# A change to a kernel

A Trainium2 kernel in raw Bass. Each change is traced through the code before it is run; then its result is given, and at the end why.

## The inputs

The reference program's inputs, by name, type and shape:

~~~text
L0_attn_x: float32 [4, 512, 256]
L0_attn_norm1_w: float32 [256]
L0_attn_wq: float32 [256, 128]
L0_attn_wk: float32 [256, 128]
L0_attn_wv: float32 [256, 256]
L0_attn_w_ig: float32 [256, 8]
L0_attn_b_ig: float32 [8]
L0_attn_w_fg: float32 [256, 8]
L0_attn_b_fg: float32 [8]
L0_attn_w_og: float32 [256, 256]
L0_attn_mh_w: float32 [256]
L0_attn_w_out: float32 [256, 256]
L0_attn_norm2_w: float32 [256]
L0_attn_w_gate: float32 [256, 1024]
L0_attn_w_up: float32 [256, 1024]
L0_attn_w_down: float32 [1024, 256]
L0_ffn_Wg: float32 [704, 256]
L0_ffn_Wu: float32 [704, 256]
L0_ffn_Wd: float32 [256, 704]
L0_ffn_Wr: float32 [8, 256]
L0_ffn_Ag: float32 [8, 16, 256]
L0_ffn_Bg: float32 [8, 704, 16]
L0_ffn_Au: float32 [8, 16, 256]
L0_ffn_Bu: float32 [8, 704, 16]
L0_ffn_Ad: float32 [8, 16, 704]
L0_ffn_Bd: float32 [8, 256, 16]
L1_attn_weight_qkv: float32 [768, 256]
L1_attn_weight_out: float32 [256, 256]
L1_ffn_w_gate: float32 [256, 1024]
L1_ffn_w_up: float32 [256, 1024]
L1_ffn_w_down: float32 [1024, 256]
~~~

## The kernel

This version passes the check below. Parts that the changes do not touch are left out, as marked.

~~~python
import concourse.bass as bass
from concourse import mybir
from contextlib import ExitStack
fp32 = mybir.dt.float32
fp32r = mybir.dt.float32r
ALU = mybir.AluOpType
ACT = mybir.ActivationFunctionType
AX = mybir.AxisListType
ds = bass.ds
P = 128
B, S, D = 4, 512, 256
C = S // P
KD = D // P
# ... lines 14 to 19 left out
H = 8
DQ, DV = P // H, D // H
# ... lines 22 to 27 left out
KB = 1024
class Signal:
    def __init__(self, sem, per, credit=0):
        self.sem, self.per, self.credit = sem, per, credit
    def at(self, turn, k):
        return turn * self.per + (k + self.credit)
class Steps:
    def __init__(self, sem, turn, per):
        self.sem, self.turn, self.per, self.n = sem, turn, per, 0
    def one(self):
        self.n += 1
        return 1
# ... lines 40 to 45 left out
        self.sem = sem
    def at(self, turn):
        return turn * 4 + 4
class Shared:
    pass
class Map:
    def __init__(self, nc, at):
        self.nc, self.at = nc, at
# ... lines 54 to 61 left out
    def pair(self, name, shape):
        return self(name + "_hi", shape, fp32r), self(name + "_lo", shape, fp32r)
# ... lines 64 to 72 left out
class Fetch:
    def __init__(self, sems, tag, groups):
        self.groups = groups
        self.sems = [sems(f"{tag}_loaded{n}") for n in range(len(groups))]
    def issue(self, eng, numbers):
        for n in numbers:
            for dst, src in self.groups[n]:
                eng.dma_start(dst, src).then_inc(self.sems[n], 16)
# ... lines 81 to 84 left out
        self.hi, self.lo, self.raw, self.turned, self.rows, self.group = hi, lo, raw, turned, rows, group
class Weights:
    def __init__(self, nc, sems, tag, banks, ident, fetch, presets, pieces):
        self.nc, self.banks, self.ident, self.fetch, self.presets, self.pieces = nc, banks, ident, fetch, presets, pieces
        self.turns = [n for n, p in enumerate(pieces) if p.turned]
        self.high, self.low = sems(f"{tag}_high"), sems(f"{tag}_low")
        self.turned = sems(f"{tag}_turned") if self.turns else None
        self.blank = sems(f"{tag}_blank") if presets else None
# ... lines 93 to 107 left out
    def turn(self, pe, late=0):
        seen = -1
        for k, n in enumerate(self.turns):
            if self.pieces[n].group != seen:
                seen = self.pieces[n].group
                pe.wait_ge(self.fetch.sems[seen], self.fetch.full(seen))
# ... lines 114 to 116 left out
            for x in self.pieces[n].turned:
                rows, cols = x.shape[0], x.shape[1]
# ... lines 119 to 122 left out
    def split_high(self, act, first=0, end=None):
        if self.presets:
            act.wait_ge(self.blank, len(self.presets))
        for n in range(self.all)[first:end]:
# ... lines 127 to 129 left out
            elif n == 0 or self.pieces[n - 1].turned or self.pieces[n - 1].group != p.group:
                act.wait_ge(self.fetch.sems[p.group], self.fetch.full(p.group))
            self.nc.scalar.activation(p.hi, self.source(n), ACT.Copy).then_inc(self.high, 1)
# ... lines 133 to 137 left out
def program(nc, x_in, norm1_w, wq, wk, wv, w_ig, b_ig, w_fg, b_fg, w_og, mh_w, w_out, norm2_w, w_gate, w_up,
            w_down, Wg, Wu, Wd, Wr, Ag, Bg, Au, Bu, Ad, Bd, wqkv, wo1, w1_gate, w1_up, w1_down, out):
    ctx = ExitStack()
    with ctx:
        def sems(name):
# ... lines 143 to 149 stand in the diff
        head_mask = keep("head_mask", [P, H])
        head_spread = keep("head_spread", [H, P])
        expert_rank = keep("expert_rank", [P, C * E])
        ones_row = keep("ones_row", [H, S])
# ... lines 154 to 159 left out
        scale_y = keep("scale_y", [P, B * C])
        res = keep("res", [P, B * C, D])
        xn = keep("xn", [P, B * C, D])
        W0 = -(-keep.at // KB) * KB
        x_tiles = x_in.rearrange("b (c p) d -> p (b c) d", p=P)
        for_ffn = ffn_fetch(nc, sems, Wg, Wu, Wd, Wr, Ag, Bg, Au, Bu, Ad, Bd)
        const_ready, x_loaded = sems("const_ready"), sems("x_loaded")
        block = nc.Block()
        with block:
# ... lines 169 to 186 left out
            def _(pool):
                steps = Steps(const_ready, 0, 0)
                nc.gpsimd.memset(ident[:, :], 0.0).then_inc(steps.sem, steps.one())
                nc.gpsimd.memset(head_mask[:, :], 1.0).then_inc(steps.sem, steps.one())
# ... lines 191 to 194 left out
                for e in range(E):
                    nc.gpsimd.memset(expert_rank[:, e::E], float(E - e)).then_inc(steps.sem, steps.one())
# ... lines 197 to 201 left out
                nc.gpsimd.affine_select(out=head_mask[:, :], in_=head_mask[:, :], compare_op=ALU.is_ge, fill=0.0,
                                              base=0, pattern=[[-DQ, H]], channel_multiplier=1).then_inc(steps.sem, steps.one())
                nc.gpsimd.affine_select(out=head_spread[:, :], in_=head_spread[:, :], compare_op=ALU.is_ge,
                                              fill=0.0, base=0, pattern=[[1, P]], channel_multiplier=-DQ).then_inc(steps.sem, steps.one())
                pool.wait_ge(steps.sem, steps.done())
                nc.gpsimd.affine_select(out=head_mask[:, :], in_=head_mask[:, :], compare_op=ALU.is_ge, fill=0.0,
                                              base=DQ - 1, pattern=[[DQ, H]], channel_multiplier=-1).then_inc(steps.sem, steps.one())
                nc.gpsimd.affine_select(out=head_spread[:, :], in_=head_spread[:, :], compare_op=ALU.is_ge,
                                              fill=0.0, base=DQ - 1, pattern=[[-1, P]], channel_multiplier=DQ).then_inc(steps.sem, steps.one())
# ... lines 211 to 214 left out
                                        op0=ALU.mult)
        g = Shared()
# ... lines 217 to 223 stand in the diff
        for_layer1 = layer1_fetch(nc, sems, wqkv, wo1, w1_gate, w1_up, w1_down)
        ffn_phase(nc, g, for_ffn, for_mlstm[-1])
# ... lines 226 to 228 left out
def moments(nc, v, st, mv, t):
    nc.vector.tensor_tensor(out=t[0][:, :], in0=st[:, :, 1], in1=st[:, :, 4], op=ALU.add).then_inc(v.sem, v.one())
    nc.vector.tensor_tensor(out=t[1][:, :], in0=st[:, :, 1], in1=st[:, :, 4], op=ALU.subtract).then_inc(v.sem, v.one())
    nc.vector.tensor_tensor(out=t[2][:, :], in0=st[:, :, 2], in1=st[:, :, 5], op=ALU.add).then_inc(v.sem, v.one())
# ... lines 233 to 236 left out
    nc.vector.scalar_tensor_tensor(out=mv[:, :, 1], in0=t[2][:, :], scalar=1.0 / D, in1=t[3][:, :], op0=ALU.mult, op1=ALU.add).then_inc(v.sem, v.one())
    nc.vector.wait_ge(v.sem, v.done())
class Hidden:
    def __init__(self, nc, g, name, units, ring, m):
        assert units % ring == 0 and units % 2 == 0
        self.nc, self.units, self.slots = nc, units, ring
        self.gate_up = g.counted(name + "_gate_up", units)
        self.silu = g.counted(name + "_silu", units)
# ... lines 245 to 257 left out
    def act_hi(self, act, i, u):
        act.wait_ge(self.hidden.sem, self.hidden.at(i, u + 1))
        act.wait_ge(self.down.sem, self.down.at(i, u + 1 - self.slots))
        self.nc.scalar.activation(self.unit(u)[0][:, :], self.h[u % 2][:, :], ACT.Copy).then_inc(self.hi.sem, 1)
# ... lines 262 to 270 left out
def expand(ap, n):
    return ap.unsqueeze(len(ap.shape)).to_broadcast(list(ap.shape) + [n])
def top(nc, size):
    return Map(nc, (nc.sbuf_top - size) // 32 * 32)
def ffn_fetch(nc, sems, Wg, Wu, Wd, Wr, Ag, Bg, Au, Bu, Ad, Bd):
    r = top(nc, 4 * (2 * FB * (D + ER) + 3 * D + F + KD * (ER + F)))
# ... lines 277 to 281 left out
    groups = []
    for dst, src in ((rg, Wg), (ru, Wu)):
        groups.append([(dst[:, 0:FB - 1, :], src[0:whole, :].rearrange("(b p) d -> p b d", p=P)), (dst[0:FT, FB - 1, :], src[whole:F, :])])
    groups.append([(rag[:, :], Ag.rearrange("e r d -> (e r) d")), (rau[:, :], Au.rearrange("e r d -> (e r) d")),
                   (rad[:, :], Ad.rearrange("e r f -> (e r) f")), (rd[:, :, :], Wd.rearrange("(k p) f -> p k f", p=P)), (rr[:, :], Wr)])
    for dst, src in ((rbg, Bg), (rbu, Bu)):
# ... lines 288 to 290 left out
            group.append((dst[0:n, b, :].rearrange("p (e r) -> p e r", r=RK), src[:, b * P:b * P + n, :].rearrange("e p r -> p e r")))
        groups.append(group)
# ... lines 293 to 303 stand in the diff
    r = top(nc, 4 * (KD * 2 * FF + NF * D))
    rgu, rd = r("p_rgu", [P, KD, 2, FF]), r("p_rd", [P, NF, D])
    rows = lambda w: w.rearrange("(k p) n -> p k n", p=P)
    groups = [[(rgu[:, :, 0, :], rows(w_gate)), (rgu[:, :, 1, :], rows(w_up)), (rd[:, :, :], rows(w_down))]]
    return rgu, rd, Fetch(sems, "mlp", groups)
def layer1_fetch(nc, sems, wqkv, wo1, w1_gate, w1_up, w1_down):
    GP = 4
    NG = NF // GP
    r = top(nc, 4 * (3 * D // P * D + KD * D + KD * 2 * FF + NF * D))
    rq, ro = r("l_rq", [P, 3 * D // P, D]), r("l_ro", [P, KD, D])
    rgu, rd = r("l_rgu", [P, KD, 2, FF]), r("l_rd", [P, NG, GP, D])
    rows = lambda w: w.rearrange("(k p) n -> p k n", p=P)
    groups = [[(rq[:, :, :], rows(wqkv)), (ro[:, :, :], rows(wo1)), (rgu[:, :, 0, :], rows(w1_gate)), (rgu[:, :, 1, :], rows(w1_up)),
               (rd[:, :, :, :], w1_down.rearrange("(c p j) n -> p c j n", p=P, j=GP))]]
    return rq, ro, rgu, rd, Fetch(sems, "l", groups)
def ffn_phase(nc, g, raws, after):
    bank, ident = g.bank, g.ident
    m = Map(nc, g.W0)
    wgu = m.pair("wgu", [P, KD, 2, FP])
    wb = m.pair("wb", [P, 2, FP])
# ... lines 324 to 335 left out
    for n, raw in ((0, rg), (1, ru)):
        for k in range(KD):
            cols = slice(k * P, (k + 1) * P)
# ... lines 339 to 357 left out
    splitting = Weights(nc, g.sems, "ffn_w", bank, ident, fetch, presets, pieces)
# ... lines 359 to 375 left out
    sg = g.counted
# ... lines 377 to 382 left out
    NPRE, NBODY = 35, 3
    pre_sem, dve_sem = g.sems("f_pre"), g.sems("f_dve")
# ... lines 385 to 390 left out
    with block:
# ... lines 392 to 396 left out
        def _(pe):
            pe.sem_inc(hid.down.sem, hid.down.credit)
            def units(i, u):
                b, t = order[u]
                pe.wait_ge(hid.hidden.sem, hid.hidden.at(i, u - 1))
                for n, o in ((0, gate(u)), (1, up(u))):
                    cols = slice(b * P, (b + 1) * P)
# ... lines 404 to 548 left out
        def _(dve):
# ... lines 550 to 554 left out
            def statistics(i, w):
# ... lines 556 to 559 left out
                nc.vector.tensor_scalar(out=vv[:, :], in0=mv[:, :, 1], scalar1=1e-5, scalar2=None, op0=ALU.add).then_inc(stats.sem, 1)
            def norm(i, w, first=False):
# ... lines 562 to 574 left out
                nc.vector.tensor_scalar(out=msq[:, :], in0=tiny[1][:, :], scalar1=1e-6, scalar2=None, op0=ALU.add).then_inc(stats.sem, 1)
            def low_x(i):
                for k in range(KD):
                    dve.wait_ge(xT_hi.sem, xT_hi.at(i, k + 1))
                    nc.vector.tensor_tensor(out=xT[1][:, k, :], in0=bank[k][:, :], in1=f32(xT[0][:, k, :]), op=ALU.subtract).then_inc(xT_lo.sem, 1)
# ... lines 580 to 582 left out
            def router_centred(i, w):
# ... lines 584 to 586 left out
                nc.vector.tensor_tensor(out=per_token(small[0]), in0=lgv, in1=expand(tiny[0][:, :], E), op=ALU.subtract).then_inc(centred.sem, 1)
            def router(i, w):
                dve.wait_ge(exped.sem, exped.at(i, 1))
                nc.vector.tensor_reduce(out=tiny[1][:, :], in_=per_token(small[1]), op=ALU.add, axis=AX.X).then_inc(w.sem, w.one())
# ... lines 591 to 593 left out
                nc.vector.tensor_tensor(out=per_token(small[2]), in0=per_token(small[1]), in1=expand(tiny[2][:, :], E), op=ALU.mult).then_inc(w.sem, w.one())
                dve.wait_ge(w.sem, w.done())
                def largest(src, one_hot, n):
                    nc.vector.tensor_reduce(out=tiny[n][:, :], in_=per_token(src), op=ALU.max, axis=AX.X).then_inc(w.sem, w.one())
                    dve.wait_ge(w.sem, w.done())
                    nc.vector.tensor_tensor(out=per_token(small[3]), in0=per_token(src), in1=expand(tiny[n][:, :], E), op=ALU.is_equal).then_inc(w.sem, w.one())
# ... lines 600 to 604 left out
                    nc.vector.tensor_tensor(out=per_token(one_hot), in0=per_token(small[4]), in1=expand(tiny[n + 1][:, :], E), op=ALU.is_equal).then_inc(w.sem, w.one())
                    dve.wait_ge(w.sem, w.done())
                largest(small[2], small[5], 3)
                nc.vector.scalar_tensor_tensor(out=small[0][:, :], in0=small[5][:, :], scalar=-4.0, in1=small[2][:, :], op0=ALU.mult, op1=ALU.add).then_inc(w.sem, w.one())
# ... lines 609 to 617 left out
                for n in range(4):
                    nc.vector.tensor_copy(selx[:, n, :].rearrange("p (x r) -> p x r", r=RK), expand(sel[:, n, :], RK)).then_inc(spread.sem, 1)
            def body(i, following):
                v = Steps(dve_sem, i, NBODY)
                w = Steps(pre_sem, following, NPRE)
# ... lines 623 to 637 left out
                nc.vector.tensor_tensor(out=zt[0][:, :], in0=zt[0][:, :], in1=zt[1][:, :], op=ALU.add).then_inc(zsum.sem, 1)
# ... lines 639 to 656 left out
            w = Steps(pre_sem, 0, NPRE)
# ... lines 658 to 667 left out
            body(B - 1, None)
def mlstm_phase(nc, g, raws, after):
    bank, ident = g.bank, g.ident
# ... lines 671 to 680 stand in the diff
    pairw = [m(f"m_pairw{n}", [P, H, P]) for n in range(2)]
    ga = m("m_ga", [P, 3, C, H])
    ga_flat = ga[:, :, :, :].rearrange("p a c h -> p (a c h)")
    presets = [(f32(wg[t][:, :, :, :]), 0.0) for t in (0, 1)] + [(v1[:, :, :], 1.0), (gr[:, :], 0.0), (ga_flat, 0.0)]
    rp, rgt, ro, fetch = raws
    pieces = [Piece(wp[0][:, k, :], wp[1][:, k, :], raw=rp[:, k, :]) for k in range(KD)]
    pieces += [Piece(wg[0][:, k, :, 0:H], wg[1][:, k, :, 0:H], raw=rgt[:, k, :, :]) for k in range(KD)]
    pieces += [Piece(wo[0][:, :, :], wo[1][:, :, :], raw=ro[:, :, :])]
    splitting = Weights(nc, g.sems, "mlstm_w", bank, ident, fetch, presets, pieces)
    ys = m("m_ys", [P, C, D])
    yT = m.pair("m_yT", [P, KD, S])
# ... lines 692 to 698 stand in the diff
    hh, sq = m("m_hh", [P, C, D]), m("m_sq", [P, C, D])
    hT = m.pair("m_hT", [P, KD, S])
    row = [m(f"m_row{n}", [H, S]) for n in range(9)]
    tg = m("m_tg", [P, C, QUADS[2] + H])
    ea = m("m_ea", [P, 3, C, H])
    gend, dec, dexp = m("m_gend", [P, C]), m("m_dec", [P, C - 1]), m("m_dexp", [P, C - 1])
    state, part = m("m_state", [P, VW]), m("m_part", [P, VW])
    den = [m(f"m_den{n}", [P, C * H]) for n in range(7)]
# ... lines 707 to 728 stand in the diff
    per_head = lambda ap: ap.rearrange("p (h e) -> p h e", e=V1)
    block = nc.Block()
    with block:
        @block.sync
        def _(sp):
            sp.wait_ge(splitting.low, splitting.all)
            after.issue(sp, range(len(after.groups)))
            with sp.Fori(0, B) as i:
# ... lines 737 to 740 left out
                src = scratch[ds(i, 1), :, :].rearrange("o h s -> o (h s)").to_broadcast([P, H * S])
                sp.dma_start(Gb[:, :, :].rearrange("p h s -> p (h s)"), src).then_inc(spread.sem, 16)
        @block.tensor
        def _(pe):
            def turn_y(i):
                pe.wait_ge(y_ready.sem, y_ready.at(i, 1))
                for k in range(KD):
                    for c in range(C):
                        last = nc.tensor.transpose(bank[k][:, c * P:(c + 1) * P], ys[:, c, k * P:(k + 1) * P], ident[:, :])
                    last.then_inc(yT_t.sem, 1)
            def project(i):
                pe.wait_ge(yT_lo.sem, yT_lo.at(i, KD))
                for n in range(2):
# ... lines 754 to 760 stand in the diff
                for c in range(C):
                    if c >= 2:
                        pe.wait_ge(kv_in.sem, kv_in.at(i, 2 * (c - 1)))
                    for k in range(KD):
                        last = product(nc, kv_bank[c % 2][:, 0:NKV], cut(yT, a, k, slice(c * P, (c + 1) * P)),
# ... lines 766 to 771 stand in the diff
                            last = product(nc, og_bank[n][:, c % 2 * D:(c % 2 + 1) * D], cut(yT, a, k, slice(c * P, (c + 1) * P)),
                                           cut(wp, a, k, Oc), k == 0 and c % 2 == 0, k == KD - 1)
                    last.then_inc(og.sem, 1)
            def turn_gates(i):
# ... lines 776 to 778 left out
                    n = QUADS[2] + H
                    last = nc.tensor.transpose(tg_bank[:, c * P:c * P + n], gr[:, c * P:(c + 1) * P], ident[0:n, 0:n])
# ... lines 781 to 797 stand in the diff
                for c in range(C):
                    cols = slice(c * P, (c + 1) * P)
                    if c:
                        pe.wait_ge(state_ready.sem, state_ready.at(i, c))
                        nc.tensor.matmul(inter_bank[:, 0:VW], qs[:, cols], state[:, :], start=True, stop=True).then_inc(inter.sem, 1)
                    if c < C - 1:
                        pe.wait_ge(ktil_ready.sem, ktil_ready.at(i, 1))
                        nc.tensor.matmul(local_bank[:, 0:VW], ktil[:, c, :], v1[:, c, :], start=True, stop=True).then_inc(local.sem, 1)
                    pe.wait_ge(PT_ready.sem, PT_ready.at(i, c + 1))
# ... lines 807 to 810 left out
                    for h in range(H):
                        last = nc.tensor.matmul(intra_bank[c % 2][:, h * V1:(h + 1) * V1], PT[c % 2][:, h, :],
# ... lines 813 to 820 left out
            def project_out(i):
                pe.wait_ge(hT_lo.sem, hT_lo.at(i, KD))
                for c in range(C):
                    for k in range(KD):
                        last = product(nc, out_bank[c // 2][:, c % 2 * D:(c % 2 + 1) * D], cut(hT, a, k, slice(c * P, (c + 1) * P)),
                                       cut(wo, a, k), k == 0 and c % 2 == 0, k == KD - 1)
                last.then_inc(x1_ready.sem, 1)
            def body(i, following):
                attend(i)
                if following is not None:
                    turn_y(following)
                    pe.wait_ge(tot_ready.sem, tot_ready.at(i, C))
                    project(following)
                    pe.wait_ge(tanhed.sem, tanhed.at(following, 2))
# ... lines 835 to 841 stand in the diff
                if following is not None:
                    turn_gates(following)
# ... lines 844 to 852 left out
        def _(act):
            def high_y(i):
                for k in range(KD):
                    act.wait_ge(yT_t.sem, yT_t.at(i, k + 1))
                    nc.scalar.activation(yT[0][:, k, :], bank[k][:, :], ACT.Copy, scale=g.norm1_col[:, k:k + 1]).then_inc(yT_hi.sem, 1)
            def gates_start(i):
                for n in range(2):
                    act.wait_ge(gates.sem, gates.at(i, n + 1))
                    nc.scalar.activation(row[n][:, :], gate_bank[n][0:H, :], ACT.Tanh, bias=g.gate_bias15[:, n:n + 1], scale=1.0 / CAP).then_inc(tanhed.sem, 1)
                act.wait_ge(tanhed.sem, tanhed.at(i, 2))
                nc.scalar.activation(row[2][:, :], row[1][:, :], ACT.Exp, scale=-CAP).then_inc(u_ready.sem, 1)
            def log_sigmoid(i):
                act.wait_ge(y1_ready.sem, y1_ready.at(i, 1))
                nc.scalar.activation(row[4][:, :], row[3][:, :], ACT.Ln).then_inc(ln_ready.sem, 1)
                act.wait_ge(ln_ready.sem, ln_ready.at(i, 1))
# ... lines 868 to 876 stand in the diff
                    nc.scalar.activation(ktok[:, c, :], kv_bank[c % 2][:, Kc], ACT.Copy).then_inc(kv_in.sem, 1)
                    nc.scalar.activation(per_head(v1[:, c, :])[:, :, 0:DV],
                                                  kv_bank[c % 2][:, Vc].rearrange("p (h e) -> p h e", e=DV), ACT.Copy).then_inc(kv_in.sem, 1)
            def copy_G(i):
                act.wait_ge(rows_ready.sem, rows_ready.at(i, 1))
                nc.scalar.activation(gr[QUADS[1]:QUADS[1] + H, :], row[7][:, :], ACT.Copy).then_inc(G_copied.sem, 1)
            def output_gate(i):
                for n in range(2):
                    act.wait_ge(og.sem, og.at(i, n + 1))
                    nc.scalar.activation(sig[:, 2 * n:2 * n + 2, :].rearrange("p c d -> p (c d)"), og_bank[n][:, :], ACT.Sigmoid).then_inc(og_in.sem, 1)
            def scales(i):
                act.wait_ge(tg_ready.sem, tg_ready.at(i, 1))
                nc.scalar.activation(tg[:, :, :], tg_bank[:, :].rearrange("p (c s) -> p c s", c=C)[:, :, 0:QUADS[2] + H], ACT.Copy).then_inc(tg_in.sem, 1)
                act.wait_ge(gend_ready.sem, gend_ready.at(i, 1))
                nc.scalar.activation(gend[:, :], gend_bank[:, 0:C], ACT.Copy).then_inc(tg_in.sem, 1)
# ... lines 892 to 895 left out
            def weights(i):
                for c in range(C):
# ... lines 898 to 909 stand in the diff
                act.wait_ge(rs0.sem, rs0.at(i, 1))
                nc.scalar.activation(den[4][:, :], den[3][:, :], ACT.Exp, scale=-0.5).then_inc(rs0.sem, 1)
            def high_h(i):
                for k in range(KD):
                    act.wait_ge(hT_t.sem, hT_t.at(i, k + 1))
                    nc.scalar.activation(hT[0][:, k, :], hT_bank[k][:, :], ACT.Copy, scale=g.mh_col[:, k:k + 1]).then_inc(hT_hi.sem, 1)
# ... lines 916 to 943 left out
        @block.gpsimd
        def _(pool):
# ... lines 946 to 964 stand in the diff
                pool.wait_ge(ea_ready.sem, ea_ready.at(i, 1))
                nc.gpsimd.tensor_tensor(
                    out=ktil[:, :, :].rearrange("p c (h d) -> p (c h) d", d=DQ), in0=ktok[:, :, :].rearrange("p c (h d) -> p (c h) d", d=DQ),
                    in1=expand(ea[:, 0, :, :].rearrange("p c h -> p (c h)"), DQ), op=ALU.mult).then_inc(ktil_ready.sem, 1)
                differ(1)
                for c in (2, 3):
                    pool.wait_ge(PT_ready.sem, PT_ready.at(i, c - 1))
                    differ(c)
        @block.vector
        def _(dve):
            per = lambda t: t[:, :, :].rearrange("p c (h d) -> p (c h) d", d=DV)
            th = tot[:, :, :].rearrange("p c (h e) -> p (c h) e", e=V1)
            def scale_x(i, w):
                for c in range(C):
                    last = nc.vector.tensor_scalar(out=ys[:, c, :], in0=g.xnf[:, ds((i * C + c) * D, D)],
                                                   scalar1=g.scale_y[:, ds(i * C + c, 1)], scalar2=None, op0=ALU.mult)
# ... lines 981 to 983 left out
            def low_y(i):
                for k in range(KD):
# ... lines 986 to 991 stand in the diff
                dve.wait_ge(y1_ready.sem, y1_ready.at(i, 1))
                nc.vector.scalar_tensor_tensor(out=row[6][:, :], in0=row[3][:, :], scalar=1.0, in1=row[2][:, :], op0=ALU.subtract, op1=ALU.subtract).then_inc(w.sem, w.one())
            def gate_rows(i, w):
# ... lines 995 to 1000 left out
                nc.vector.tensor_tensor_scan(out=row[8][:, :], data0=g.ones_row[:, :], data1=row[6][:, :], initial=0.0, op0=ALU.mult, op1=ALU.add).then_inc(w.sem, w.one())
                dve.wait_ge(w.sem, w.done())
                nc.vector.scalar_tensor_tensor(out=gr[0:H, :], in0=row[0][:, :], scalar=CAP, in1=row[8][:, :], op0=ALU.mult, op1=ALU.add).then_inc(w.sem, w.one())
# ... lines 1004 to 1007 left out
            def scales(i, w):
                dve.wait_ge(tg_in.sem, tg_in.at(i, 2))
# ... lines 1010 to 1015 left out
            def attend(i, v):
                def add_up(c):
# ... lines 1018 to 1020 left out
                    else:
                        dve.wait_ge(v.sem, v.done())
                        nc.vector.tensor_tensor(out=tot[:, c, :], in0=intra_bank[c % 2][:, 0:VW], in1=tot[:, c, :], op=ALU.add).then_inc(tot_ready.sem, 1)
                dve.wait_ge(dexp_ready.sem, dexp_ready.at(i, 1))
                for c in range(C):
                    dve.wait_ge(scores.sem, scores.at(i, c + 1))
# ... lines 1027 to 1039 stand in the diff
                        nc.vector.tensor_tensor(out=per_head(tot[:, c, :]), in0=per_head(inter_bank[:, 0:VW]),
                                                  in1=expand(ea[:, 1, c, :], V1), op=ALU.mult).then_inc(v.sem, v.one())
                    if c < C - 1:
                        dve.wait_ge(local.sem, local.at(i, c + 1))
                        dst = state if c == 0 else part
                        last = nc.vector.tensor_tensor(out=per_head(dst[:, :]), in0=per_head(local_bank[:, 0:VW]),
                                                       in1=expand(g.head_mask[:, :], V1), op=ALU.mult)
                        if c == 0:
                            last.then_inc(state_ready.sem, 1)
                        else:
                            last.then_inc(v.sem, v.one())
                            dve.wait_ge(v.sem, v.done())
                            nc.vector.scalar_tensor_tensor(out=state[:, :], in0=state[:, :], scalar=dexp[:, c - 1:c],
                                                                          in1=part[:, :], op0=ALU.mult, op1=ALU.add).then_inc(state_ready.sem, 1)
                add_up(C - 1)
            def divide(i, v):
# ... lines 1056 to 1062 left out
                nc.vector.tensor_tensor(out=per(hh), in0=th[:, :, 0:DV], in1=expand(den[0][:, :], DV), op=ALU.mult).then_inc(v.sem, v.one())
                dve.wait_ge(v.sem, v.done())
            def mean_square(i, v):
                nc.vector.tensor_tensor(out=per(sq), in0=per(hh), in1=per(hh), op=ALU.mult).then_inc(v.sem, v.one())
                dve.wait_ge(v.sem, v.done())
                nc.vector.tensor_reduce(out=den[1][:, :], in_=per(sq), op=ALU.add, axis=AX.X).then_inc(v.sem, v.one())
                dve.wait_ge(v.sem, v.done())
                nc.vector.tensor_scalar(out=den[2][:, :], in0=den[1][:, :], scalar1=1.0 / DV, scalar2=1e-6, op0=ALU.mult, op1=ALU.add).then_inc(ms_ready.sem, 1)
            def norm(i, v):
# ... lines 1072 to 1076 left out
                nc.vector.tensor_scalar(out=den[5][:, :], in0=den[6][:, :], scalar1=-0.5, scalar2=1.5, op0=ALU.mult, op1=ALU.add).then_inc(v.sem, v.one())
# ... lines 1078 to 1080 left out
                nc.vector.tensor_tensor(out=per(sq), in0=per(hh), in1=expand(den[6][:, :], DV), op=ALU.mult).then_inc(v.sem, v.one())
# ... lines 1082 to 1088 left out
            def add(i, v):
                dve.wait_ge(x1_ready.sem, x1_ready.at(i, 1))
                for n in range(2):
                    at = g.xnf[:, ds(i * C * D + n * 2 * D, 2 * D)]
                    last = nc.vector.tensor_tensor(out=at, in0=out_bank[n][:, :], in1=at, op=ALU.add)
                    last.then_inc(v.sem, v.one())
            def body(i, following):
                v = Steps(dve_sem, i, NBODY)
                if following is None:
# ... lines 1098 to 1102 left out
                    add(i, v)
                    v.close("mlstm body")
                    return
                w = Steps(pre_sem, following, NPRE)
                scale_x(following, w)
                attend(i, v)
                low_y(following)
                divide(i, v)
# ... lines 1111 to 1116 stand in the diff
                scales(following, w)
                v.close("mlstm body")
                w.close("mlstm pre")
            w = Steps(pre_sem, 0, NPRE)
            scale_x(0, w)
            splitting.split_low(dve)
# ... lines 1123 to 1128 stand in the diff
            body(B - 1, None)
def mlp_phase(nc, g, raws, after):
    bank, ident = g.bank, g.ident
    a = slice(None)
    m = Map(nc, g.W0)
    wgu = m.pair("p_wgu", [P, KD, 2, FF])
    wd = m.pair("p_wd", [P, NF, D])
# ... lines 1136 to 1138 left out
    splitting = Weights(nc, g.sems, "mlp_w", bank, ident, fetch, [], pieces)
    junk, ys = m("p_junk", [P, D]), m("p_ys", [P, C, D])
    sq, ms, rs = m("p_sq", [P, C]), m("p_ms", [P, C]), m("p_rs", [P, C])
    yT = m.pair("p_yT", [P, KD, S])
    hid = Hidden(nc, g, "p", NF, 4, m)
    sg = g.counted
    squared, ms_ready, powed, y_ready = sg("p_sq", C), sg("p_ms", 1), sg("p_pow", 1), sg("p_y", 1)
    yT_t, yT_hi, yT_lo, added, acc_free = sg("p_yTt", KD), sg("p_yThi", KD), sg("p_yTlo", KD), sg("p_added", 1), sg("p_acc", 1, 1)
    norm_sem, sum_sem = g.sems("p_norm"), g.sems("p_sum")
    acc = [bank[6], bank[7]]
# ... lines 1149 to 1151 left out
    with block:
# ... lines 1153 to 1195 left out
        def _(act):
# ... lines 1197 to 1203 left out
            def high_y(i, first=False):
                if not first:
                    act.wait_ge(hid.gate_up.sem, hid.gate_up.at(i, 0))
                for k in range(KD):
                    act.wait_ge(yT_t.sem, yT_t.at(i, k + 1))
                    nc.scalar.activation(yT[0][:, k, :], turn_bank[k][:, :], ACT.Copy, scale=g.norm2_col[:, k:k + 1]).then_inc(yT_hi.sem, 1)
# ... lines 1210 to 1227 left out
        def _(pool):
            with pool.Fori(0, B) as i:
# ... lines 1230 to 1232 left out
                nc.gpsimd.tensor_tensor(out=at, in0=at, in1=g.xnf[:, ds(i * C * D, C * D)], op=ALU.add).then_inc(added.sem, 1)
# ... lines 1234 to 1280 left out
def layer1_phase(nc, g, raws, out):
    bank, ident = g.bank, g.ident
    a = slice(None)
    bf16 = mybir.dt.bfloat16
    L = B
# ... lines 1286 to 1292 left out
    rq, ro, rgu, rd, fetch = raws
    pieces = []
    for k in range(KD):
        cols = slice(k * P, (k + 1) * P)
# ... lines 1297 to 1326 left out
    sg = g.counted
    stats, powed, x_ready = sg("l_stats", 1), sg("l_pow", 1), sg("l_x", 1)
    xT_t, xT_hi, xT_lo = sg("l_xTt", 2), sg("l_xThi", 2), sg("l_xTlo", 2)
    qkv, qk_in, v_in = sg("l_qkv", L), sg("l_qkin", 2 * L), sg("l_vin", L)
# ... lines 1331 to 1337 left out
    NPRE, NBODY = 13, 10
# ... lines 1339 to 1344 left out
    with block:
# ... lines 1346 to 1536 left out
        def _(dve):
# ... lines 1538 to 1558 left out
            def body(i, following):
                v = Steps(dve_sem, i, NBODY)
                w = Steps(pre_sem, following, NPRE)
# ... lines 1562 to 1564 left out
                def reduce_scores(l):
                    dve.wait_ge(prods.sem, prods.at(i, l + 1))
                    nc.vector.tensor_reduce(out=sc[:, l, 0:l + 1, :].rearrange("p m h -> p (m h)"),
                                                       in_=prod[l % 2][:, 0:(l + 1) * D].rearrange("p (x d) -> p x d", d=DH1), op=ALU.add, axis=AX.X).then_inc(reduced.sem, 1)
# ... lines 1569 to 1605 left out
                nc.vector.tensor_reduce(out=sm[:, :, :], in_=by_head(e3), op=ALU.add, axis=AX.X).then_inc(v.sem, v.one())
# ... lines 1607 to 1628 left out
                for l in range(L):
                    dve.wait_ge(weighted.sem, weighted.at(i, l + 1))
                    nc.vector.tensor_reduce(out=o[:, l, :], in_=prod[l % 2][:, 0:(l + 1) * D].rearrange("p (m e) -> p e m", e=D),
                                                      op=ALU.add, axis=AX.X).then_inc(summed.sem, 1)
# ... lines 1633 to 1640 left out
                for n in range(2):
                    at = res4[:, 2 * n:2 * n + 2, ds(i, 1), :].rearrange("p l c d -> p l (c d)")
                    last = nc.vector.tensor_tensor(out=at, in0=acc[n][:, :].rearrange("p (l d) -> p l d", d=D), in1=at, op=ALU.add)
# ... lines 1644 to 1649 left out
            w = Steps(pre_sem, 0, NPRE)
# ... lines 1651 to 1657 left out
            body(C - 1, None)
NAMES = ["L0_attn_x", "L0_attn_norm1_w", "L0_attn_wq", "L0_attn_wk", "L0_attn_wv", "L0_attn_w_ig", "L0_attn_b_ig",
         "L0_attn_w_fg", "L0_attn_b_fg", "L0_attn_w_og", "L0_attn_mh_w", "L0_attn_w_out", "L0_attn_norm2_w",
# ... lines 1661 to 1666 stand in the diff
    from concourse.bass_utils import run_bass_kernel_spmd as _run
    nc = _bacc.Bacc("TRN2", target_bir_lowering=False, num_devices=1)
# ... lines 1669 to 1674 stand in the diff
    program(nc, *args, out)
    return _run(nc, [arrays], core_ids=[0]).results[0]["out_x"]
~~~

## The check

Each version is built for the chip and then run in the instruction-level simulator with its race detector on. The run must end, and the outputs must be finite and agree with the reference within bounds. A version can fail by a data race, a semaphore race, a deadlock, NaN or inf, wrong values, a read of memory that it has not written, or a refusal by the build. The simulator fills memory that was never written with NaN and refuses most reads of bytes that still belong to an earlier tile. The race detector takes semaphore waits and drains, with what follows from them, as order. Queue order serves between TensorE's matmuls and transposes, except in the row-tile case below; on another engine it does not order a compute instruction's write after an earlier compute instruction's read, whatever the distance. It also counts as data races, when nothing orders them, two engines on one PSUM bank and 32-partition quadrant, reads included; two matmuls from different row tiles of one tiling mode into one bank and quadrant; and two Pool instructions in which different Q7 cores both read or both write the same 16 partitions, the cores being counted from each operand's start partition. A wait on an engine's compute instruction covers its earlier compute instructions. Most reads of SBUF or PSUM bytes last written under another tensor's name are refused, padding included.

## Change 1, to the kernel above

~~~diff
--- before.py
+++ after.py
@@ -143,7 +143,8 @@
             return ctx.enter_context(nc.semaphore(name))
         def counted(name, per, credit=0):
             return Signal(sems(name), per, credit)
-        bank = [ctx.enter_context(nc.psum_tensor(f"bank{n}", [P, 512], fp32)) for n in range(8)]
+        psum = ctx.enter_context(nc.psum_tensor("bank", [P, 8, 512], fp32))
+        bank = [psum[:, n, :] for n in range(8)]
         keep = Map(nc, -(-nc.sbuf_base // KB) * KB)
         ident = keep("ident", [P, P])
         minus_half = keep("minus_half", [P, 16])
@@ -217,7 +218,7 @@
         g.ident, g.causal, g.head_mask, g.head_spread = ident, causal, head_mask, head_spread
         g.minus_half, g.expert_rank, g.ones_row = minus_half, expert_rank, ones_row
         g.norm1_col, g.norm2_col, g.mh_col, g.gate_bias15 = norm1_col, norm2_col, mh_col, gate_bias15
-        g.scale_y, g.bank, g.W0, g.sems, g.counted = scale_y, bank, W0, sems, counted
+        g.scale_y, g.bank, g.psum, g.W0, g.sems, g.counted = scale_y, bank, psum, W0, sems, counted
         g.res, g.xnf = res[:, :, :].rearrange("p t d -> p (t d)"), xn[:, :, :].rearrange("p t d -> p (t d)")
         for_mlstm = mlstm_fetch(nc, sems, wq, wk, wv, w_ig, w_fg, w_og, w_out)
         for_mlp = mlp_fetch(nc, sems, w_gate, w_up, w_down)
@@ -293,11 +294,11 @@
     groups.append([(rbd[:, k, :].rearrange("p (e r) -> p e r", r=RK), Bd[:, k * P:(k + 1) * P, :].rearrange("e p r -> p e r")) for k in range(KD)])
     return rg, ru, rbg, rbu, rag, rau, rad, rbd, rd, rr, Fetch(sems, "ffn", groups)
 def mlstm_fetch(nc, sems, wq, wk, wv, w_ig, w_fg, w_og, w_out):
-    r = top(nc, 4 * KD * (2 * P + 2 * D + 2 * H + D))
-    rp, rgt, ro = r("m_rp2", [P, KD, 2 * P + 2 * D]), r("m_rg2", [P, KD, 2, H]), r("m_ro2", [P, KD, D])
+    r = top(nc, 4 * KD * (3 * P + 2 * D + 2 * H + D))
+    rp, rgt, ro = r("m_rp2", [P, KD, 3 * P + 2 * D]), r("m_rg2", [P, KD, 2, H]), r("m_ro2", [P, KD, D])
     rows = lambda w: w.rearrange("(k p) n -> p k n", p=P)
-    groups = [[(rp[:, :, 0:P], rows(wk)), (rp[:, :, P:P + D], rows(wv)), (rp[:, :, P + D:2 * P + D], rows(wq)),
-               (rp[:, :, 2 * P + D:2 * P + 2 * D], rows(w_og)),
+    groups = [[(rp[:, :, 0:P], rows(wk)), (rp[:, :, P:P + D], rows(wv)), (rp[:, :, P + D:3 * P + D], rows(wq)),
+               (rp[:, :, 3 * P + D:3 * P + 2 * D], rows(w_og)),
                (rgt[:, :, 0, :], rows(w_ig)), (rgt[:, :, 1, :], rows(w_fg)), (ro[:, :, :], rows(w_out))]]
     return rp, rgt, ro, Fetch(sems, "mlstm", groups)
 def mlp_fetch(nc, sems, w_gate, w_up, w_down):
@@ -671,10 +672,11 @@
     a = slice(None)
     m = Map(nc, g.W0)
     NKV = P + D
-    wp = m.pair("wp", [P, KD, 2 * P + 2 * D])
+    wp = m.pair("wp", [P, KD, 3 * P + 2 * D])
     wg = m.pair("wg", [P, KD, 2, P])
     wo = m.pair("wo", [P, KD, D])
-    Kc, Vc, Qc, Oc = slice(0, P), slice(P, NKV), slice(NKV, NKV + P), slice(NKV + P, NKV + P + D)
+    Kc, Vc, Oc = slice(0, P), slice(P, NKV), slice(NKV + 2 * P, NKV + 2 * P + D)
+    Qc = [slice(NKV + n * P, NKV + (n + 1) * P) for n in range(2)]
     VW = H * V1
     v1 = m("m_v1", [P, C, VW])
     gr = m("m_gr", [QUADS[2] + H, S])
@@ -692,7 +694,7 @@
     qs, kT = m("m_qs", [P, S]), m("m_kT", [P, S])
     ktok, ktil = m("m_ktok", [P, C, P]), m("m_ktil", [P, C, P])
     sig = m("m_sig", [P, C, D])
-    qbd = [m(f"m_qbd{n}", [P, H, P]) for n in range(2)]
+    q2 = m("m_q2", [P, 2, S])
     Gb = m("m_Gb", [P, H, S])
     PT = [m(f"m_PT{n}", [P, H, P]) for n in range(2)]
     tot = m("m_tot", [P, C, VW])
@@ -707,22 +709,21 @@
     scratch = nc.dram_tensor("m_scratch", (B, H, S), fp32, kind="Internal").ap()
     sg = g.counted
     y_ready, yT_t, yT_hi, yT_lo = sg("m_y", 1), sg("m_yTt", 2), sg("m_yThi", 2), sg("m_yTlo", 2)
-    gates, qk, kv, og = sg("m_gates", 2), sg("m_qk", 2), sg("m_kv", C), sg("m_og", 2)
-    tanhed, qk_in, kv_in, og_in = sg("m_tanh", 2), sg("m_qkin", 2), sg("m_kvin", 2 * C), sg("m_ogin", 2)
+    gates, qk, kv, og = sg("m_gates", 2), sg("m_qk", 3), sg("m_kv", C), sg("m_og", 2)
+    tanhed, qk_in, kv_in, og_in = sg("m_tanh", 2), sg("m_qkin", 3), sg("m_kvin", 2 * C), sg("m_ogin", 2)
     u_ready, y1_ready, ln_ready, rows_ready = sg("m_u", 1), sg("m_y1", 1), sg("m_ln", 2), sg("m_rows", 2)
     G_copied, stored, spread = sg("m_Gc", 1), sg("m_stored", 16), sg("m_spread", 16)
     tg_ready, gend_ready, tg_in = sg("m_tg_t", 1), sg("m_gend", 1), sg("m_tg_in", 2)
     ga_ready, ea_ready, dec_ready, dexp_ready = sg("m_ga", 1), sg("m_ea", 1), sg("m_dec", 1), sg("m_dexp", 1)
-    q_late = sg("m_qlate", C - 2)
-    q_spread, diff, weight, ktil_ready = sg("m_qspread", 2), sg("m_diff", C), sg("m_weight", C), sg("m_ktil", 1)
+    q_whole, diff, weight, ktil_ready = sg("m_qwhole", 1), sg("m_diff", C), sg("m_weight", C), sg("m_ktil", 1)
     scores, PT_ready = sg("m_scores", C), sg("m_PT", C)
     intra, inter, local, state_ready, tot_ready = sg("m_intra", C), sg("m_inter", C - 1), sg("m_local", C - 1), sg("m_state", C - 1), sg("m_tot", C)
     ms_ready, rs0, h_ready = sg("m_ms", 1), sg("m_rs0", 2), sg("m_hready", 1)
     hT_t, hT_hi, hT_lo, x1_ready = sg("m_hTt", 2), sg("m_hThi", 2), sg("m_hTlo", 2), sg("m_x1", 1)
-    NPRE, NBODY = 10, 22
+    NPRE, NBODY = 10, 18
     pre_sem, dve_sem, pool_sem = g.sems("m_pre"), g.sems("m_dve"), g.sems("m_pool")
-    gate_bank, q_bank, k_bank, kv_bank = [bank[2], bank[3]], bank[4], bank[5], [bank[6], bank[7]]
-    og_bank, score_bank = [bank[0], bank[1]], [bank[0], bank[1]]
+    gate_bank, q_bank, k_bank, kv_bank = [bank[2], bank[3]], [bank[4], bank[0]], bank[5], [bank[6], bank[7]]
+    og_bank, score_banks = [bank[0], bank[1]], g.psum[:, 0:4, 0:2 * P]
     tg_bank, gend_bank = bank[2], bank[3]
     intra_bank, inter_bank, local_bank = [bank[4], bank[5]], bank[6], bank[7]
     hT_bank, out_bank = [bank[2], bank[3]], [bank[4], bank[5]]
@@ -754,7 +755,7 @@
                     for k in range(KD):
                         last = product(nc, gate_bank[n][:, :], cut(wg, a, k, n), cut(yT, a, k), k == 0, k == KD - 1)
                     last.then_inc(gates.sem, 1)
-                for o, cols in ((q_bank, Qc), (k_bank, Kc)):
+                for o, cols in ((q_bank[0], Qc[0]), (k_bank, Kc), (q_bank[1], Qc[1])):
                     for k in range(KD):
                         last = product(nc, o[:, :], cut(wp, a, k, cols), cut(yT, a, k), k == 0, k == KD - 1)
                     last.then_inc(qk.sem, 1)
@@ -766,6 +767,8 @@
                                        cut(wp, a, k, slice(0, NKV)), k == 0, k == KD - 1)
                     last.then_inc(kv.sem, 1)
             def output_gate(i):
+                pe.wait_ge(qk_in.sem, qk_in.at(i, 3))
+                pe.wait_ge(q_whole.sem, q_whole.at(i, 1))
                 for n in range(2):
                     for c in (2 * n, 2 * n + 1):
                         for k in range(KD):
@@ -781,17 +784,13 @@
                 last.then_inc(tg_ready.sem, 1)
                 nc.tensor.matmul(gend_bank[:, 0:C], g.head_spread[:, :], row[7][:, P - 1::P], start=True, stop=True).then_inc(gend_ready.sem, 1)
             def attend(i):
-                pe.wait_ge(qk_in.sem, qk_in.at(i, 2))
                 pe.wait_ge(kv_in.sem, kv_in.at(i, 2 * C))
                 pe.wait_ge(og_in.sem, og_in.at(i, 2))
+                pe.wait_ge(tg_in.sem, tg_in.at(i, 2))
                 def score(c):
-                    if c < 2:
-                        pe.wait_ge(q_spread.sem, q_spread.at(i, c + 1))
-                    else:
-                        pe.wait_ge(q_late.sem, q_late.at(i, c - 1))
-                    for n in range(2):
-                        last = nc.tensor.matmul(score_bank[n][:, :], kT[:, c * P:(c + 1) * P],
-                                                qbd[c % 2][:, n * H // 2:(n + 1) * H // 2, :].rearrange("p h s -> p (h s)"),
+                    for r in range(H // 2):
+                        rows = slice(r * 2 * DQ, (r + 1) * 2 * DQ)
+                        last = nc.tensor.matmul(score_banks[:, r, :], kT[rows, c * P:(c + 1) * P], q2[rows, :, c * P:(c + 1) * P],
                                                 start=True, stop=True)
                     last.then_inc(scores.sem, 1)
                 score(0)
@@ -835,7 +834,6 @@
                 turn_h(i)
                 if following is not None:
                     output_gate(following)
-                    pe.wait_ge(qk_in.sem, qk_in.at(following, 2))
                 else:
                     pe.wait_ge(tot_ready.sem, tot_ready.at(i, C))
                 project_out(i)
@@ -868,9 +866,11 @@
                 nc.scalar.activation(row[5][:, :], row[4][:, :], ACT.Exp, scale=-1.0).then_inc(ln_ready.sem, 1)
             def copy_qk(i):
                 act.wait_ge(qk.sem, qk.at(i, 1))
-                nc.scalar.activation(qs[:, :], q_bank[:, :], ACT.Copy, scale=float(DQ) ** -0.5).then_inc(qk_in.sem, 1)
+                nc.scalar.activation(q2[:, 0, :], q_bank[0][:, :], ACT.Copy, scale=float(DQ) ** -0.5).then_inc(qk_in.sem, 1)
                 act.wait_ge(qk.sem, qk.at(i, 2))
                 nc.scalar.activation(kT[:, :], k_bank[:, :], ACT.Copy).then_inc(qk_in.sem, 1)
+                act.wait_ge(qk.sem, qk.at(i, 3))
+                nc.scalar.activation(q2[:, 1, :], q_bank[1][:, :], ACT.Copy, scale=float(DQ) ** -0.5).then_inc(qk_in.sem, 1)
             def copy_kv(i):
                 for c in range(C):
                     act.wait_ge(kv.sem, kv.at(i, c + 1))
@@ -898,12 +898,6 @@
                     act.wait_ge(diff.sem, diff.at(i, c + 1))
                     w = pairw[c % 2][:, :, :].rearrange("p h s -> p (h s)")
                     nc.scalar.activation(w, w, ACT.Exp).then_inc(weight.sem, 1)
-                    if c < C - 2:
-                        act.wait_ge(scores.sem, scores.at(i, c + 1))
-                        for h in range(H):
-                            last = nc.scalar.activation(qbd[c % 2][:, h, :], qs[:, (c + 2) * P:(c + 3) * P], ACT.Copy,
-                                                        scale=g.head_mask[:, h:h + 1])
-                        last.then_inc(q_late.sem, 1)
             def inverse_root(i):
                 act.wait_ge(ms_ready.sem, ms_ready.at(i, 1))
                 nc.scalar.activation(den[3][:, :], den[2][:, :], ACT.Ln).then_inc(rs0.sem, 1)
@@ -946,19 +940,12 @@
             splitting.preset()
             with pool.Fori(0, B) as i:
                 steps = Steps(pool_sem, i, C)
-                pool.wait_ge(qk_in.sem, qk_in.at(i, 1))
-                def spread_q(c):
-                    nc.gpsimd.tensor_tensor(
-                        out=qbd[c % 2][:, :, :], in0=qs[:, c * P:(c + 1) * P].unsqueeze(1).to_broadcast([P, H, P]),
-                        in1=expand(g.head_mask[:, :], P), op=ALU.mult).then_inc(q_spread.sem, 1)
                 def differ(c):
                     nc.gpsimd.tensor_tensor(out=pairw[c % 2][:, :, :], in0=expand(tg[:, c, 0:H], P),
                                                   in1=Gb[:, :, c * P:(c + 1) * P], op=ALU.subtract).then_inc(steps.sem, steps.one())
                     pool.wait_ge(steps.sem, steps.done())
                     nc.gpsimd.tensor_tensor(out=pairw[c % 2][:, :, :], in0=pairw[c % 2][:, :, :],
                                                     in1=g.causal[:, :].unsqueeze(1).to_broadcast([P, H, P]), op=ALU.add).then_inc(diff.sem, 1)
-                spread_q(0)
-                spread_q(1)
                 pool.wait_ge(tg_in.sem, tg_in.at(i, 1))
                 pool.wait_ge(spread.sem, spread.at(i, 16))
                 differ(0)
@@ -986,6 +973,10 @@
                     dve.wait_ge(yT_hi.sem, yT_hi.at(i, k + 1))
                     nc.vector.scalar_tensor_tensor(out=yT[1][:, k, :], in0=bank[k][:, :], scalar=g.norm1_col[:, k:k + 1],
                                                             in1=f32(yT[0][:, k, :]), op0=ALU.mult, op1=ALU.subtract).then_inc(yT_lo.sem, 1)
+            def whole_q(i):
+                dve.wait_ge(qk_in.sem, qk_in.at(i, 3))
+                nc.vector.scalar_tensor_tensor(out=qs[:, :], in0=q_bank[1][:, :], scalar=float(DQ) ** -0.5, in1=q2[:, 0, :],
+                                               op0=ALU.mult, op1=ALU.add).then_inc(q_whole.sem, 1)
             def gates_start(i, w):
                 dve.wait_ge(u_ready.sem, u_ready.at(i, 1))
                 nc.vector.tensor_scalar(out=row[3][:, :], in0=row[2][:, :], scalar1=1.0, scalar2=None, op0=ALU.add).then_inc(y1_ready.sem, 1)
@@ -1027,13 +1018,8 @@
                     dve.wait_ge(weight.sem, weight.at(i, c + 1))
                     if c >= 2:
                         dve.wait_ge(intra.sem, intra.at(i, c - 1))
-                    for n in range(2):
-                        last = nc.vector.tensor_tensor(out=PT[c % 2][:, n * H // 2:(n + 1) * H // 2, :].rearrange("p h s -> p (h s)"),
-                                                       in0=score_bank[n][:, :],
-                                                       in1=pairw[c % 2][:, n * H // 2:(n + 1) * H // 2, :].rearrange("p h s -> p (h s)"), op=ALU.mult)
-                        if n == 0:
-                            last.then_inc(v.sem, v.one())
-                    last.then_inc(PT_ready.sem, 1)
+                    by_pair = lambda t: t[:, :, :].rearrange("p (r n) s -> p r (n s)", n=2)
+                    nc.vector.tensor_tensor(out=by_pair(PT[c % 2]), in0=score_banks, in1=by_pair(pairw[c % 2]), op=ALU.mult).then_inc(PT_ready.sem, 1)
                     if c:
                         add_up(c - 1)
                         dve.wait_ge(inter.sem, inter.at(i, c))
@@ -1111,6 +1097,7 @@
                 gates_start(following, w)
                 mean_square(i, v)
                 gate_rows(following, w)
+                whole_q(following)
                 norm(i, v)
                 low_h(i)
                 add(i, v)
@@ -1123,6 +1110,7 @@
             low_y(0)
             gates_start(0, w)
             gate_rows(0, w)
+            whole_q(0)
             scales(0, w)
             with dve.Fori(0, B - 1) as i:
                 body(i, i + 1)
@@ -1661,6 +1649,11 @@
          "L0_attn_w_gate", "L0_attn_w_up", "L0_attn_w_down", "L0_ffn_Wg", "L0_ffn_Wu", "L0_ffn_Wd", "L0_ffn_Wr",
          "L0_ffn_Ag", "L0_ffn_Bg", "L0_ffn_Au", "L0_ffn_Bu", "L0_ffn_Ad", "L0_ffn_Bd", "L1_attn_weight_qkv",
          "L1_attn_weight_out", "L1_ffn_w_gate", "L1_ffn_w_up", "L1_ffn_w_down"]
+def apart(np, a):
+    out = np.zeros((D, 2, H // 2, 2, DQ), a.dtype)
+    for n in range(2):
+        out[:, n, :, n, :] = a.reshape(D, H // 2, 2, DQ)[:, :, n, :]
+    return out.reshape(D, 2 * P)
 def kernel(**inputs):
     import numpy as _np
     import concourse.bacc as _bacc
@@ -1669,6 +1662,8 @@
     arrays, args = {}, []
     for name in NAMES:
         a = _np.ascontiguousarray(inputs[name])
+        if name == "L0_attn_wq":
+            a = apart(_np, a)
         arrays[f"in_{name}"] = a
         args.append(nc.dram_tensor(f"in_{name}", a.shape, mybir.dt.from_np(a.dtype), kind="ExternalInput").ap())
     out = nc.dram_tensor("out_x", (B, S, D), fp32, kind="ExternalOutput").ap()
~~~

### Trace

1. Hunks in order.
 - Eight PSUM tensors become one `psum` [128, 8, 512]; `bank[n]` is a slice of it, and `g.psum` is added.
 - The q weight raw grows from P to 2P columns: `rp` 768 to 896 wide, `top` size +1024 bytes.
 - `wp` pair is 896 wide, `Qc` becomes two slices, `Oc` shifts by P.
 - `qbd` (2 × 4 KiB) goes; `q2` [P, 2, S] (4 KiB) comes.
 - `qk`, `qk_in` per turn 2 to 3; `q_late`, `q_spread` go; `q_whole` comes; NBODY 22 to 18.
 - `q_bank` = banks 4 and 0; `score_banks` = banks 0..3, columns 0..255.
 - PE: a second q product, waits in `output_gate`, a `tg_in` wait in `attend`, four K=32 matmuls in `score`, one wait removed before `project_out`.
 - ACT: third copy; late q spreading removed. Pool: `spread_q` and its `qk_in` wait removed. DVE: `whole_q`, one PT product.
 - Host: `apart` widens wq.

2. Values. DQ = 16, so `rows` for r covers partitions 32r..32r+31, heads 2r and 2r+1. `out[:, n, :, n, :] = a.reshape(D, H // 2, 2, DQ)[:, :, n, :]` puts even heads in half 0 and odd heads in half 1, zeros elsewhere. `q2[rows, n, :]` thus holds head 2r+n with zeros on its neighbour, and the K=32 product is k_h·q_h. It lands in bank r, columns n*128+s. `by_pair` reads `"p (r n) s -> p r (n s)"`, so h = 2r+n on `PT` and `pairw`. The indices agree. `whole_q` forms scaled odd heads from bank 0 plus already scaled even heads in `q2[:, 0, :]`, the full scaled q for `inter`.

3. Weight columns: K 0..127, V 128..383, q 384..639, og 640..895. The fetch writes `P + D:3 * P + D` = 384..639 and `3 * P + D:` = 640..895. `Qc` gives 384..511 and 512..639, `Oc` starts at 640. Every column is written, with wq now [256, 256].

4. Legality. Each score matmul writes 256 fp32 columns, 1 KiB, within one bank. Operands start at partitions 0, 32, 64, 96; the Trainium skill's TensorE page names these as row tile starts and measures four K=32 row tiles running together. The PT product has one PSUM input spanning four banks and one SBUF input, fp32 to SBUF; `whole_q` also has a single PSUM tensor input. Both are within the access rules.

5. Do row tiles collide? Tile r writes only bank r, for every c. Bank 3 also receives `gend_bank`, with `g.head_spread` on K=8, row tile 0, then score r=3 from row tile 3. Queue order would not serve there. The added `pe.wait_ge(tg_in.sem, tg_in.at(i, 2))` follows ACT's copy of gend, which waits `gend_ready`. That closes it, and bank 2 with the tg transposes as well.

6. Score banks from chunk to chunk: DVE waits `scores.at(i, c + 1)`, on the r=3 matmul; matmuls complete in program order, and the wait covers the earlier three. PE waits `PT_ready.at(i, c + 1)` in each trip; the call of score(c+1) stands in lines left out behind that wait, and that wait was needed for banks 0 and 1 already. After c=3, PE has waited PT_ready 4, before `turn_y` touches banks 0, 1 and `project` touches 2, 3.

7. Bank 0 as `q_bank[1]`. Before it, bank 0 holds turned y, read by ACT and DVE; `project` waits `yT_lo.at(i, KD)`, and DVE's low_y waits yT_hi, so both reads are done. After it, ACT reads on qk 3, DVE reads on qk_in 3, so they do not overlap. PE overwrites in `output_gate` after waits on qk_in 3 and q_whole 1. No conflict. Turn 0 reaches values 3 and 1, a middle turn i=1 values 6 and 2, the last turn 12 and 4.

8. Banks 4 and 5: the removed wait before `project_out(i)` ordered ACT's q and k reads. `output_gate(following)` just before it now waits qk_in 3 of the same turn. With following None, the wait happened in the previous body. Before `project`, `tot_ready.at(i, C)` covers intra's readers.

9. SBUF reuse. `q2` and `kT` of turn i+1 are written by ACT after qk waits on PE instructions later than attend(i)'s scores. `q2[:, 0, :]` is also read by DVE in whole_q(i); PE waited q_whole(i) in output_gate(i), ahead of those increments, so ACT is ordered behind it. `qs` is rewritten by whole_q(i+1) after attend(i) on DVE waited `inter.at(i, 3)`. In turn 0, attend reads q2, kT, qs after output_gate(0), which must precede `og_in.at(i, 2)`.

10. Pool lost its qk_in wait. Does differ(0) of turn i+1 overwrite `pairw[0]` too early? It waits `tg_in.at(i, 1)`; ACT's copy follows tg_ready from PE's turn_gates, which follows PT_ready 4 of the previous turn. The same chain serves `pairw[1]`. For c=2 and 3 the PT_ready waits remain. ACT's removed `scores` wait served only qbd.

11. Counts. The old PT loop gave one v increment per chunk, C = 4; 22 − 4 = 18, matching NBODY. The four were on half products that no v consumer reads; `add_up` waits v.done() for `tot`. whole_q uses neither v nor w.

12. Could the loop lock up? DVE whole_q(following) waits qk_in 3 before norm(i), and PE's turn_h(i) needs norm's output. qk_in 3 needs PE's project(following), issued before turn_h, and ACT's copy_qk. ACT's body order lies in lines 916 to 943, left out. copy_kv must come before turn_h already, since `project` waits kv_in for c = 2 and 3. Only a copy_qk placed after high_h would lock; nothing printed shows that.

13. Space: mlstm's map changes by +2048 (wp pair) − 8192 + 4096 = −2048 bytes. The raw area grows 1024 bytes at the top, alongside the ffn map, whose total cannot be formed. The slices `bank[n]` are full-bank APs with the same indexing in the printed uses.

14. Weighing: no printed line yields a fault. The riskiest new access is score r=3 into bank 3 after the K=8 gend matmul from another row tile, closed by the `tg_in.at(i, 2)` wait. What remains is the unseen ACT order and 1 KiB of room in ffn. The forecast is that this version should pass.

Verdict before the run: it passes the check (chance of passing: 82 in 100).

### Result

The version passed the check. It also gave the right result on a Trainium2 chip.

## Why change 1 passed

A near version failed with a data race:

~~~text
PsumBankConflict: PSUM bank conflict (core 0): DVE READ(bank) and the earlier Activation READ(bank) both use PSUM bank 0, partitions 0-31, and nothing orders them: the earlier instruction is Activation instruction #244 and engine DVE is only synchronized with Activation instructions through #242.
Prior Instruction I-2791 : ACT Activation wait:S[m_qk]>=3 out=[dt.float32@m_q2_2240_set+512:[[1024, 128], [1, 512]]] in=[dt.float32@bank_set:[[4096, 128], [1, 512]], 0, 0.25, 0] func=ActivationFunctionType.Copy  update:S[m_qkin]++1
[cut]
~~~

From that version to this one:

~~~diff
--- before.py
+++ after.py
@@ -975,6 +975,5 @@
                                                             in1=f32(yT[0][:, k, :]), op0=ALU.mult, op1=ALU.subtract).then_inc(yT_lo.sem, 1)
             def whole_q(i):
-                dve.wait_ge(qk_in.sem, qk_in.at(i, 1))
-                dve.wait_ge(qk.sem, qk.at(i, 3))
+                dve.wait_ge(qk_in.sem, qk_in.at(i, 3))
                 nc.vector.scalar_tensor_tensor(out=qs[:, :], in0=q_bank[1][:, :], scalar=float(DQ) ** -0.5, in1=q2[:, 0, :],
                                                op0=ALU.mult, op1=ALU.add).then_inc(q_whole.sem, 1)
~~~

The weak spot is bank 0 in its new role as `q_bank[1]`. It has two readers on different engines: ACT's copy into `q2[:, 1, :]` and DVE's `whole_q`. Both only read, but the Trainium skill's PSUM page counts read against read on one bank and quadrant as a collision, and the check counts it as a data race.

`dve.wait_ge(qk_in.sem, qk_in.at(i, 3))` keeps them apart, because the third `qk_in` increment sits on ACT's read of bank 0. That wait also covers the earlier copy into `q2[:, 0, :]`.

The near version waited for `qk_in.at(i, 1)` and `qk.at(i, 3)`. These give DVE its data, since the first q copy and the bank 0 product are done, yet `qk` 3 releases ACT and DVE together. The message names that pair: `Activation instruction #244`, waiting on `S[m_qk]>=3`, with DVE synchronized only through #242, which is likely the first q copy.

PE overwrites bank 0 in `output_gate` only after `qk_in.at(i, 3)` and `q_whole.at(i, 1)`. The row-tiled scores put row tile r in bank r alone. The `tg_in.at(i, 2)` wait separates them from the earlier writes to banks 2 and 3.

The trace in hindsight. The forecast was right. Step 7 decided it: "ACT reads on qk 3, DVE reads on qk_in 3, so they do not overlap" is exactly what the near version lacked. One clause is false: step 12 says "Only a copy_qk placed after high_h would lock", but PE's `output_gate` now waits `qk_in.at(i, 3)` before it posts `og`, so a copy_qk placed after ACT's own `output_gate` would lock as well. Step 14 ranked the score write to bank 3 as riskiest, while the near run shows the two readers of bank 0 breaking. Step 12 rested on the unprinted ACT order, and step 13 on a ffn total that could not be formed. The pass settles these two for the build and the simulator.

To carry over. When a change gives one PSUM bank readers on two engines, check that the second reader waits on the first reader's own completion, since a shared wait on the producing matmul leaves the two reads free to collide.
